# A change to a kernel

A Trainium2 kernel in raw Bass. Each change is traced through the code before it is run; then its result is given, and at the end why.

## The inputs

From the reference program:

~~~python
kernel_name = 'mk_gnn_resnorm_d4_gnn_r8_f4ad85'
~~~

The reference program's inputs, by name, type and shape:

~~~text
x: float32 [1250, 512]
src: int32 [40000]
dst: int32 [40000]
edge_attr_32: float32 [40000, 32]
edge_attr_4: float32 [40000, 4]
edge_attr_96: float32 [40000, 96]
L0_gnn_W1: float32 [608, 1024]
L0_gnn_b1: float32 [1024]
L0_gnn_W2: float32 [1024, 1024]
L0_gnn_b2: float32 [1024]
L0_gnn_W3: float32 [1024, 512]
L0_gnn_b3: float32 [512]
L0_gnn_gamma: float32 [512]
L0_gnn_beta: float32 [512]
L1_gnn_W_pre0: float32 [128, 128]
L1_gnn_b_pre0: float32 [128]
L1_gnn_W_pre1: float32 [128, 128]
L1_gnn_W_nd0: float32 [128, 128]
L1_gnn_b_nd0: float32 [128]
L1_gnn_W_nd1: float32 [128, 128]
L1_gnn_W_g1: float32 [256, 256]
L1_gnn_b_g1: float32 [256]
L1_gnn_W_g2: float32 [256, 256]
L1_gnn_b_g2: float32 [256]
L1_gnn_W_f1: float32 [32, 32]
L1_gnn_W_f2: float32 [32, 512]
L1_gnn_W_s1: float32 [384, 32]
L1_gnn_W_s2: float32 [32, 512]
L1_gnn_W_o0: float32 [128, 128]
L1_gnn_b_o0: float32 [128]
L1_gnn_W_o1: float32 [128, 128]
L2_gnn_W_l: float32 [512, 512]
L2_gnn_b_l: float32 [512]
L2_gnn_W_r: float32 [512, 512]
L2_gnn_gamma: float32 [512]
L2_gnn_beta: float32 [512]
L3_gnn_Wq: float32 [2, 512, 512]
L3_gnn_bq: float32 [2, 512]
L3_gnn_Wk: float32 [2, 512, 512]
L3_gnn_Wv: float32 [2, 512, 512]
L3_gnn_Wo: float32 [2, 512, 512]
L3_gnn_bo: float32 [2, 512]
L3_gnn_W1: float32 [2, 256, 512]
L3_gnn_b1: float32 [2, 256]
L3_gnn_W2: float32 [2, 512, 256]
L3_gnn_b2: float32 [2, 512]
L3_gnn_g1: float32 [2, 512]
L3_gnn_beta1: float32 [2, 512]
L3_gnn_g2: float32 [2, 512]
L3_gnn_beta2: float32 [2, 512]
L3_gnn_ln_g: float32 [512]
L3_gnn_ln_b: float32 [512]
~~~

## The kernel

This version passes the check below. Parts that the changes do not touch are left out, as marked.

~~~python
from contextlib import ExitStack
import concourse.bass as bass
from concourse import mybir
P = 128
NODES, EDGES, D = 1250, 40000, 512
TILES = -(-NODES // P)
COLS = TILES * P
LAST = NODES - (TILES - 1) * P
SUB = 4
GROUP = SUB * P
GROUPS = (EDGES + TILES * (GROUP - 1)) // GROUP
GROUPS += -GROUPS % 4
EP = 125
EF = EDGES // EP
SLOTS = 4
CHUNK = 16
EA96, EA32, EA4 = 96, 32, 4
C_OTHER, C_KEY, REC = 132, 133, 136
# ... lines 19 to 27 left out
I32 = mybir.dt.int32
# ... lines 29 to 31 left out
class Steps:
    def __init__(self, engine, sem, base=0):
        self.engine, self.sem, self.base, self.n = engine, sem, base, 0
    def done(self, ins):
        ins.then_inc(self.sem, 1)
        self.n += 1
    def settle(self):
        self.engine.wait_ge(self.sem, self.base + self.n)
# ... lines 40 to 48 left out
def sort_edges(k):
    nc, a = k.nc, k.a
    with ExitStack() as ctx:
# ... lines 52 to 64 left out
        before = sb("before", [EP, EP])
# ... lines 66 to 82 left out
        hot = [sb(f"other_hot{b}", [EP, COLS], BF16) for b in range(4)]
# ... lines 84 to 95 left out
        hot_ready, hot_used, sums_out = k.sem("hot_ready"), k.sem("hot_used"), k.sem("sums_out")
# ... lines 97 to 107 left out
        with nc.Block() as block:
            @block.sync
            def _(sp):
# ... lines 111 to 113 left out
                sp.dma_start(k.records.rearrange("(g p t) c -> p g (t c)", p=P, t=SUB),
                             blank[:].rearrange("p t c -> p (t c)")[:, None, :]
                             .broadcast_to([P, GROUPS, SUB * REC])).then_inc(blanked, 16)
# ... lines 117 to 119 left out
                def fetch(b, i, first, last):
                    at = bass.ds((2 * i + b) * CHUNK, CHUNK)
# ... lines 122 to 124 left out
                    sp.dma_start(stage[b][:, :, 0:EA96], ea96[:, at]).then_inc(features_in[b], 16)
                    sp.dma_start(stage[b][:, :, EA96:EA96 + EA32], ea32[:, at]).then_inc(features_in[b], 16)
                    sp.dma_start(stage[b][:, :, EA96 + EA32:C_OTHER], ea4[:, at]).then_inc(features_in[b], 16)
                chunks(sp, fetch)
            @block.gpsimd
            def _(pool):
# ... lines 131 to 146 left out
                def scatter(b, i, first, last):
                    pool.wait_ge(staged[b], 2 * i + 2)
                    pool.wait_ge(blanked, 16)
                    pool.sem_inc(k.pool_ready, 1)
# ... lines 151 to 156 left out
            def _(pe):
# ... lines 158 to 161 left out
                def add_up(b, i, first, last):
                    pe.wait_ge(split_dve, 2 * (2 * i + b) + 2)
                    for f in range(CHUNK):
                        pe.wait_ge(hot_ready, (2 * i + b) * CHUNK + f + 1)
# ... lines 166 to 186 left out
            def _(dve):
# ... lines 188 to 192 left out
                v.memset(blank[:, :, C_KEY:C_KEY + 1], -1.0).then_inc(blank_ready, 1)
# ... lines 194 to 238 left out
                def fill(b, i, first, last):
                    n = 2 * i + b
                    at = bass.ds(n * CHUNK, CHUNK)
# ... lines 242 to 245 left out
                    v.tensor_copy(stage[b][:, :, C_OTHER:C_OTHER + 1].bitcast(I32),
                                  other_i[:, at].unsqueeze(2)).then_inc(staged[b], 1)
                    v.tensor_copy(stage[b][:, :, C_KEY:C_KEY + 1], local[:, at].unsqueeze(2)).then_inc(staged[b], 1)
                    v.tensor_copy(other_c[b][:], other_f[:, at]).then_inc(picked, 1)
# ... lines 250 to 254 left out
                    for f in range(CHUNK):
                        if not (first and b == 0 and f < 4):
                            dve.wait_ge(hot_used, n * CHUNK + f - 3)
                        v.tensor_scalar(hot[f % 4][:], k.node[0:EP, :], other_c[b][:, f:f + 1], None,
                                        ALU.is_equal).then_inc(hot_ready, 1)
                chunks(dve, fill)
def count_edges(k):
    nc = k.nc
    with ExitStack() as ctx:
# ... lines 264 to 266 left out
        record = [sb(f"record{b}", [P, SUB, REC]) for b in range(2)]
# ... lines 268 to 271 left out
        rec_in = [k.sem(f"rec_in{b}") for b in range(2)]
# ... lines 273 to 280 left out
        with nc.Block() as block:
            @block.sync
            def _(sp):
# ... lines 284 to 286 left out
                for b in range(2):
                    sp.dma_start(record[b][:], view[b]).then_inc(rec_in[b], 16)
                with sp.Fori(1, GROUPS // 2) as i:
                    for b in range(2):
                        sp.wait_ge(tile_counted, i * 2 * SUB + (b - 1) * SUB)
                        sp.dma_start(record[b][:], k.records[bass.ds(i * 2 * GROUP + b * GROUP, GROUP), :]
                                     .rearrange("(p t) c -> p t c", p=P)).then_inc(rec_in[b], 16)
# ... lines 294 to 297 left out
            def _(pool):
                nc.gpsimd.memset(counts[:], 0.0).then_inc(cleared, 1)
                def one_hots(b):
                    nc.gpsimd.tensor_copy(src_f[b][:], record[b][:, :, C_OTHER].bitcast(I32)).then_inc(src_float, 1)
                    for t in range(SUB):
                        last = nc.gpsimd.tensor_scalar(to_b[b][:, t], k.lane[:], record[b][:, t, C_KEY:C_KEY + 1], None, ALU.is_equal)
                    last.then_inc(targets_hot, 1)
                for b in range(2):
                    pool.wait_ge(rec_in[b], 16)
                    one_hots(b)
                with pool.Fori(1, GROUPS // 2) as i:
                    for b in range(2):
                        pool.wait_ge(rec_in[b], i * 16 + 16)
                        pool.sem_inc(k.pool_ready, 1)
# ... lines 312 to 330 left out
            def _(dve):
                v = nc.vector
                dve.wait_ge(cleared, 1)
                def add(b, g):
# ... lines 335 to 337 left out
                    v.tensor_tensor(here, here, ps[b].rearrange("p c n -> p (c n)")[:, 0:COLS],
                                    ALU.add).then_inc(group_added, 1)
                def hot(b, i, first):
                    dve.wait_ge(src_float, i * 2 + b + 1)
                    for t in range(SUB):
# ... lines 343 to 345 left out
                        v.tensor_scalar(frm[t % 2][:], k.node[:], src_f[b][:, t:t + 1], None,
                                        ALU.is_equal).then_inc(source_hot, 1)
# ... lines 348 to 432 left out
        for i, (x, w, at) in enumerate(ts):
# ... lines 434 to 437 left out
def normalize(k, mean_of, x, pieces, width, scale=None, shift=None, plus=None, before=None, needs=()):
    nc = k.nc
    chunks = [(c, min(BANK, mean_of - c)) for c in range(0, mean_of, BANK)]
    with ExitStack() as ctx:
# ... lines 442 to 446 left out
        with nc.Block() as block:
# ... lines 448 to 452 left out
            def _(dve):
# ... lines 454 to 467 left out
                v.tensor_scalar(mv[:, :, 1], mv[:, :, 1], EPS, None, ALU.add).then_inc(k.variances, 1)
# ... lines 469 to 529 left out
        normalize(k, D, k.x, TILES, D, before=keep)
# ... lines 531 to 539 left out
def tensor_nodes(k, ctx):
# ... lines 541 to 549 left out
    with ExitStack() as ctx:
# ... lines 551 to 612 left out
        k.tables = k.sem("tables")
        rest2 = sb("rest2", [P, TILES, 384])
        with nc.Block() as block:
            @block.sync
            def _(sp):
                sp.dma_start(k.p1_d.rearrange("(t p) c -> p t c", p=P), p1[:, :, 0:384]).then_inc(k.tables, 16)
                sp.wait_ge(k.tables, 16)
# ... lines 620 to 630 left out
        with nc.Block() as block:
# ... lines 632 to 636 left out
            def _(dve):
# ... lines 638 to 642 left out
                v.tensor_tensor(n1[:], hid[:, 0], hid[:, 1], ALU.add)
                st.done(v.tensor_tensor(gate[:], xp[:, 3], xp[:, 3], ALU.mult))
                st.settle()
                st.done(v.tensor_tensor(n1[:], n1[:], gate[:], ALU.add))
        sig = sb("sig", [P, 2, COLS])
        features_out(k, 2, lambda j: [(wg1[:, 0, j * P:(j + 1) * P], xp[:, 0]), (wg1[:, 1, j * P:(j + 1) * P], n1[:])],
                     lambda act, j, at, ps: add_bias(k, act, hid[:, j, at], ps, bg1[:, j:j + 1]))
        s5, s6 = k.sem("sigmoid_done"), k.sem("silu_done")
        with nc.Block() as block:
# ... lines 652 to 655 left out
            def _(dve):
                dve.wait_ge(s5, 1)
                nc.vector.tensor_tensor(hid[:], hid[:], sig[:], ALU.mult).then_inc(s6, 1)
        g0 = sig[:, 0]
        features_out(k, 2, lambda j: [(wg2[:, i, j * P:(j + 1) * P], hid[:, i]) for i in range(2)],
                     lambda act, j, at, ps: add_bias(k, act, (gate if j else g0)[:, at], ps, bg2[:, j:j + 1]))
        s7 = k.sem("gated")
        with nc.Block() as block:
            @block.vector
            def _(dve):
                nc.vector.tensor_tensor(xp[:, 1:4], xp[:, 1:4], gate[:][:, None, :].broadcast_to([P, 3, COLS]),
                                        ALU.mult).then_inc(s7, 1)
# ... lines 668 to 671 left out
        with nc.Block() as block:
            @block.sync
            def _(sp):
                sp.dma_start(k.xs_d.rearrange("(t p) c -> p t c", p=P), xs[:]).then_inc(k.tables, 16)
                sp.wait_ge(k.tables, 32)
# ... lines 677 to 691 left out
class Turn:
    def __init__(self, rnd, slot, slots, count):
        self.round, self.slot = rnd + slot // slots, slot % slots
        self.g = self.round * slots + self.slot
        self.count = count
        self.fixed = isinstance(rnd, int)
        self.two = self.slot % 2
    def exists(self):
        return not self.fixed or 0 <= self.g < self.count
    def reaches(self, g):
        return not self.fixed or self.g >= g
def in_turn(engine, step, ahead, behind, slots, count, peeled):
    def at(rnd, slot):
        step(lambda d: Turn(rnd, slot + d, slots, count))
    for g in range(-ahead, peeled * slots):
        at(0, g)
    with engine.Fori(peeled, count // slots - 1) as i:
        for slot in range(slots):
            at(i, slot)
    for g in range(count - slots, count + behind):
        at(0, g)
def over_groups(engine, step, ahead, behind):
    in_turn(engine, step, ahead, behind, SLOTS, GROUPS, 2)
def over_tiles(engine, step, ahead, behind):
    in_turn(engine, step, ahead, behind, 2, TILES, 1)
def edge_hidden(k):
    nc = k.nc
    with ExitStack() as ctx:
        def sb(name, shape, dt=F32):
            return ctx.enter_context(nc.sbuf_tensor(name, shape, dt))
        record = [sb(f"rec_h{b}", [P, SUB, REC]) for b in range(SLOTS)]
        source = [sb(f"source{b}", [P, SUB, 384]) for b in range(SLOTS)]
        hot = [sb(f"hot{b}", [P, SUB, P], BF16) for b in range(2)]
# ... lines 725 to 731 left out
        parts = [sb(f"parts{b}", [64, 3, GROUP], BF16) for b in range(SLOTS)]
        half = sb("half", [64, 1])
        rec_in = [k.sem(f"h_rec_in{b}") for b in range(SLOTS)]
        source_in = [k.sem(f"h_source_in{b}") for b in range(SLOTS)]
        stored = [k.sem(f"h_stored{b}") for b in range(SLOTS)]
        hot_ready, flipped, hot_copied = k.sem("h_hot"), k.sem("h_flipped"), k.sem("h_hot_copied")
# ... lines 738 to 749 left out
        with nc.Block() as block:
            @block.sync
            def _(sp):
                def fetch(n):
                    if n.reaches(SLOTS):
                        sp.wait_ge(flipped, n.g - SLOTS + 1)
                        sp.sem_inc(k.sp_ready, 1)
                        sp.wait_ge(source_in[n.slot], 64 * n.round)
                    sp.dma_start(record[n.slot][:], k.records[bass.ds(n.g * GROUP, GROUP), :]
                                 .rearrange("(p t) c -> p t c", p=P)).then_inc(rec_in[n.slot], 16)
                def store(n):
                    sp.wait_ge(cast, 2 * n.g + 2)
                    sp.sem_inc(k.sp_ready, 1)
                    sp.wait_ge(rest_out, 2 * n.g + 2)
                    for blk, part in enumerate((2, 0, 1, 0)):
                        sp.dma_start(k.stack_d[bass.ds(n.g * 256 + blk * 64, 64), :],
                                     parts[n.slot][:, part]).then_inc(stored[n.slot], 16)
                def step(near):
                    if near(3).exists():
                        fetch(near(3))
                    if near(-3).exists():
                        store(near(-3))
                over_groups(sp, step, 3, 3)
            @block.gpsimd
            def _(pool):
                nc.gpsimd.memset(half[:], 0.5).then_inc(halved, 1)
                def gather(near):
                    n = near(0)
                    pool.wait_ge(rec_in[n.slot], 16 * n.round + 16)
                    if n.reaches(SLOTS):
                        pool.wait_ge(multiplied, (n.g - SLOTS + 1) * SUB)
                    pool.wait_ge(k.tables, 32)
                    pool.sem_inc(k.pool_ready, 1)
                    for t in range(SUB):
                        nc.gpsimd.indirect_dma_start(
                            source[n.slot][:, t, :], None, k.p1_d[:, :],
                            bass.IndirectOffsetOnAxis(ap=record[n.slot][:, t, C_OTHER:C_OTHER + 1].bitcast(I32), axis=0)
                        ).then_inc(source_in[n.slot], 16)
                over_groups(pool, gather, 0, 0)
            @block.tensor
            def _(pe):
                def flips(n):
                    pe.wait_ge(hot_ready, n.g + 1)
                    if n.reaches(1):
                        pe.wait_ge(hot_copied, n.g)
                        pe.wait_ge(attr_copied, n.g)
                    for t in range(SUB):
                        nc.tensor.transpose(ps_hot[:, t * P:(t + 1) * P], hot[n.two][:, t], k.ident_b[:])
                    for t in range(SUB):
                        last = nc.tensor.transpose(ps_attr[:, t * P:(t + 1) * P], record[n.slot][:, t, EA96:EA96 + EA32],
                                                   k.ident[:])
                    last.then_inc(flipped, 1)
                def target(n, row_tile, t):
                    if n.reaches(1) or t >= 2:
                        pe.wait_ge(multiplied, n.g * SUB + t - 1)
                    for j in range(3):
                        last = nc.tensor.matmul(ps_target[t % 2], hot_t[n.two][:, t * P:(t + 1) * P],
                                                k.p1_parts[:, bass.ds(row_tile * (3 * 384) + j * 384, 384)],
                                                start=j == 0, stop=j == 2)
                    last.then_inc(target_out, 1)
                def ip_flips(n):
                    pe.wait_ge(summed, n.g * SUB + SUB)
                    if n.reaches(1):
                        pe.wait_ge(ip_copied, n.g)
                    for t in range(SUB):
                        last = nc.tensor.transpose(ps_ip[:, t * P:(t + 1) * P], ip[n.two][:, t], k.ident[:])
                    last.then_inc(ip_flipped, 1)
                def begin_hidden(n, row_tile):
                    pe.wait_ge(attr_copied, n.g + 1)
                    if n.reaches(2):
                        pe.wait_ge(hidden_out, n.g - 1)
                    nc.tensor.matmul(ps_hid[n.two], k.hid_f[:], attr_t[n.two][:], start=True, stop=False)
                    for j in range(3):
                        last = nc.tensor.matmul(ps_hid[n.two], k.ph_parts[:, bass.ds(row_tile * (3 * P) + j * P, P)],
                                                hot_t[n.two][:], start=False, stop=False)
                    last.then_inc(begun, 1)
                def end_hidden(n):
                    pe.wait_ge(ip_copied, n.g + 1)
                    nc.tensor.matmul(ps_hid[n.two], k.hid_s[:], ip_t[:], start=False, stop=True).then_inc(hidden_in, 1)
                def step(near):
                    here, ahead, behind = near(0), near(1), near(-1)
                    if here.exists():
                        pe.wait_ge(hot_copied, here.g + 1)
                        row_tile = pe.value_load(k.group_tile[0:1, bass.ds(here.g, 1)], min_val=0, max_val=TILES - 1)
                        target(here, row_tile, 0)
                        target(here, row_tile, 1)
                    if behind.exists():
                        ip_flips(behind)
                    if ahead.exists():
                        flips(ahead)
                    if here.exists():
                        target(here, row_tile, 2)
                    if behind.exists():
                        end_hidden(behind)
                    if here.exists():
                        target(here, row_tile, 3)
                        begin_hidden(here, row_tile)
                over_groups(pe, step, 1, 1)
            @block.scalar
            def _(act):
# ... lines 850 to 852 left out
                def soften(n):
                    act.wait_ge(hidden_in, n.g + 1)
                    if n.reaches(1):
                        act.wait_ge(hidden_out, n.g)
                    s.activation(size[:], ps_hid[n.two][0:64], ACT.Abs).then_inc(soft, 1)
# ... lines 858 to 861 left out
                def copy_ip(n):
                    act.wait_ge(ip_flipped, n.g + 1)
                    if n.reaches(1):
                        act.wait_ge(hidden_in, n.g)
                    s.activation(ip_t[:], ps_ip, ACT.Copy).then_inc(ip_copied, 1)
                def cast_part(n, j):
                    if j == 0:
                        act.wait_ge(hidden_out, n.g + 1)
                        if n.reaches(SLOTS):
                            act.wait_ge(stored[n.slot], 64 * n.round)
# ... lines 872 to 874 left out
                def copy_hot(n):
                    act.wait_ge(flipped, n.g + 1)
                    if n.reaches(2):
                        act.wait_ge(begun, n.g - 1)
                    s.activation(hot_t[n.two][:], ps_hot, ACT.Copy).then_inc(hot_copied, 1)
                def copy_attr(n):
                    s.activation(attr_t[n.two][:], ps_attr, ACT.Copy).then_inc(attr_copied, 1)
                def step(near):
                    ahead, behind, last = near(1), near(-1), near(-2)
                    if last.exists():
                        soften(last)
                    if behind.exists():
                        copy_ip(behind)
                    if ahead.exists():
                        copy_hot(ahead)
                    if last.exists():
                        cast_part(last, 0)
                    if ahead.exists():
                        copy_attr(ahead)
                    if last.exists():
                        cast_part(last, 1)
                over_groups(act, step, 1, 2)
            @block.vector
            def _(dve):
                v = nc.vector
                def one_hots(n):
                    dve.wait_ge(rec_in[n.slot], 16 * n.round + 16)
                    if n.reaches(2):
                        dve.wait_ge(flipped, n.g - 1)
                    for t in range(SUB):
                        last = v.tensor_scalar(hot[n.two][:, t], k.lane[:], record[n.slot][:, t, C_KEY:C_KEY + 1], None,
                                               ALU.is_equal)
                    last.then_inc(hot_ready, 1)
                def multiply(n, t):
                    e = n.g * SUB + t
                    if t == 0:
                        dve.wait_ge(source_in[n.slot], 64 * n.round + 64)
                    dve.wait_ge(target_out, e + 1)
                    if n.reaches(1) or t >= 2:
                        dve.wait_ge(summed, e - 1)
                    v.tensor_tensor(prod[t % 2][:], ps_target[t % 2].rearrange("p (m u) -> p m u", m=3),
                                    source[n.slot][:, t].rearrange("p (m u) -> p m u", m=3),
                                    ALU.mult).then_inc(multiplied, 1)
                def sum_up(n, t):
                    e = n.g * SUB + t
                    if t == 0 and n.reaches(2):
                        dve.wait_ge(ip_flipped, n.g - 1)
                    dve.wait_ge(multiplied, e + 1)
                    v.tensor_reduce(ip[n.two][:, t], prod[t % 2][:].rearrange("p m u -> p u m"), AX.X,
                                    ALU.add).then_inc(summed, 1)
                def join(n):
                    dve.wait_ge(soft, 3 * n.g + 3)
                    if n.reaches(1):
                        dve.wait_ge(rest_out, 2 * n.g)
                    v.scalar_tensor_tensor(hidden[:], ps_hid[n.two][0:64], 0.0, size[:], ALU.max, ALU.add
# ... lines 930 to 936 left out
                def step(near):
                    here, ahead, last = near(0), near(1), near(-2)
                    if ahead.exists():
                        one_hots(ahead)
                    if here.exists():
                        multiply(here, 0)
                        multiply(here, 1)
                        sum_up(here, 0)
                    if last.exists():
                        join(last)
                    if here.exists():
                        sum_up(here, 1)
                        multiply(here, 2)
                        multiply(here, 3)
                    if last.exists():
                        take_off(last, 0)
                    if here.exists():
                        sum_up(here, 2)
                        sum_up(here, 3)
                    if last.exists():
                        take_off(last, 1)
                over_groups(dve, step, 1, 2)
def edge_messages(k, summed_x):
    nc = k.nc
    with ExitStack() as ctx:
        def sb(name, shape, dt=F32):
            return ctx.enter_context(nc.sbuf_tensor(name, shape, dt))
        record = [sb(f"rec_m{b}", [P, SUB, REC]) for b in range(SLOTS)]
        source = [sb(f"xsrc{b}", [P, SUB, D]) for b in range(SLOTS)]
        stack = [sb(f"stack{b}", [P, 2, GROUP], BF16) for b in range(SLOTS)]
        hot = [sb(f"mhot{b}", [P, SUB, P]) for b in range(2)]
        left = [sb(f"left{b}", [P, 4, P]) for b in range(2)]
        w = [sb(f"weights{b}", [P, 4, P]) for b in range(2)]
        z = [sb(f"z{b}", [P, P]) for b in range(2)]
        vz = [sb(f"vz{b}", [P, P]) for b in range(2)]
        message = [sb(f"message{t}", [P, 4, P]) for t in range(SUB)]
        second = [sb(f"second{t}", [P, 3, P]) for t in range(SUB)]
        rec_in = [k.sem(f"m_rec_in{b}") for b in range(SLOTS)]
        stack_in = [k.sem(f"m_stack_in{b}") for b in range(SLOTS)]
        source_in = [k.sem(f"m_source_in{b}") for b in range(SLOTS)]
        cleared, hot_ready, weights_in, left_out = k.sem("m_cleared"), k.sem("m_hot"), k.sem("m_weights"), k.sem("m_left")
        work, message_ready, sent = k.sem("m_work"), k.sem("m_ready"), k.sem("m_sent")
        outer_done, added = k.sem("m_outer"), k.sem("m_added")
        z_begun, v_ready, second_ready = k.sem("m_z_begun"), k.sem("m_v_ready"), k.sem("m_second_ready")
        ps_f = [k.psum[:, b].rearrange("p (q u) -> p q u", q=4) for b in range(2)]
        ps_s = [k.psum[:, 2 + b].rearrange("p (q u) -> p q u", q=4) for b in range(2)]
        ps_sum = [k.psum[:, 4 + b] for b in range(2)]
        SH = EA96 + EA32
        WORK = 5
        def at(near, t):
            return near(t // SUB), t % SUB
        with nc.Block() as block:
            @block.sync
            def _(sp):
                for b in range(SLOTS):
                    sp.wait_ge(k.stored[b], GROUPS // SLOTS * 64)
                def fetch(near):
                    n = near(2)
                    if not n.exists():
                        return
                    if n.reaches(SLOTS):
                        sp.wait_ge(sent, (n.g - SLOTS + 1) * SUB)
                        sp.sem_inc(k.sp_ready, 1)
                        sp.wait_ge(source_in[n.slot], 64 * n.round)
                    sp.dma_start(record[n.slot][:], k.records[bass.ds(n.g * GROUP, GROUP), :]
                                 .rearrange("(p t) c -> p t c", p=P)).then_inc(rec_in[n.slot], 16)
                    for blk in range(4):
                        sp.dma_start(stack[n.slot][32 * blk:32 * blk + 32],
                                     k.stack_d[bass.ds(n.g * 256 + blk * 64, 64), :]
                                     .rearrange("(s r) c -> r s c", s=2)).then_inc(stack_in[n.slot], 16)
                over_groups(sp, fetch, 2, 0)
# ... lines 1008 to 1038 stand in the diff
                    e = n.g * SUB + t
                    if t == 0:
                        pe.wait_ge(stack_in[n.slot], 64 * n.round + 64)
                    if n.reaches(1) or t >= 2:
                        pe.wait_ge(outer_done, e - 1)
                    for ps, kind in ((ps_f, 0), (ps_s, 1)):
                        for j in range(2):
                            last = nc.tensor.matmul(ps[t % 2].rearrange("p q u -> p (q u)"),
                                                    stack[n.slot][:, kind, t * P:(t + 1) * P], k.mix[:, kind, j],
                                                    start=j == 0, stop=j == 1)
# ... lines 1049 to 1058 stand in the diff
                    pe.wait_ge(second_ready, e + 1)
                    nc.tensor.matmul(ps_sum[n.two][:, P:D], hot[n.two][:, t], second[t][:].rearrange("p q u -> p (q u)"),
                                     start=False, stop=t == SUB - 1).then_inc(sent, 1)
                def step(near):
# ... lines 1063 to 1070 stand in the diff
                def left_factor(n, t):
                    e = n.g * SUB + t
                    if t == 0:
                        act.wait_ge(rec_in[n.slot], 16 * n.round + 16)
                    act.wait_ge(weights_in, e + 1)
                    if n.reaches(1) or t >= 2:
                        act.wait_ge(outer_done, e - 1)
                    nc.scalar.activation(left[t % 2][:, 0:4:2], ps_f[t % 2][:, 0:4:2], ACT.Copy,
                                         scale=record[n.slot][:, t, SH:SH + 1]).then_inc(left_out, 1)
                    nc.scalar.activation(left[t % 2][:, 1:4:2], ps_f[t % 2][:, 1:4:2], ACT.Copy).then_inc(left_out, 1)
                def begin_z(n, t):
                    e = n.g * SUB + t
                    if t == 0:
                        act.wait_ge(source_in[n.slot], 64 * n.round + 64)
                    if n.reaches(1) or t >= 2:
                        act.wait_ge(message_ready, e - 1)
                    nc.scalar.activation(z[t % 2][:], source[n.slot][:, t, P:2 * P], ACT.Copy,
                                         scale=record[n.slot][:, t, SH + 1:SH + 2]).then_inc(z_begun, 1)
                def second_part(n, t):
                    e = n.g * SUB + t
                    act.wait_ge(v_ready, e + 1)
                    if n.reaches(1):
                        act.wait_ge(sent, e - SUB + 1)
                    for m in range(3):
                        last = nc.scalar.activation(second[t][:, m], vz[t % 2][:], ACT.Copy,
                                                    scale=record[n.slot][:, t, SH + 1 + m:SH + 2 + m])
                    last.then_inc(second_ready, 1)
                def step(near):
                    for t in range(SUB):
                        if at(near, t + 1)[0].exists():
                            left_factor(*at(near, t + 1))
                            begin_z(*at(near, t + 1))
                        if near(0).exists():
                            second_part(near(0), t)
                over_groups(act, step, 1, 0)
            @block.vector
            def _(dve):
                v = nc.vector
                dve.wait_ge(cleared, 1)
                def tile(n, t):
                    e = n.g * SUB + t
                    st = Steps(dve, work, e * WORK)
# ... lines 1113 to 1137 stand in the diff
                    dve.wait_ge(sent, n.g * SUB + SUB)
                    if n.reaches(1):
                        dve.wait_ge(added, n.g)
                    nt = dve.value_load(k.group_tile[0:1, bass.ds(n.g, 1)], min_val=0, max_val=TILES - 1)
                    here = summed_x[:, bass.ds(nt * D, D)]
                    v.tensor_tensor(here, here, ps_sum[n.two], ALU.add).then_inc(added, 1)
                def step(near):
                    for t in range(SUB):
                        if near(0).exists():
# ... lines 1147 to 1153 stand in the diff
    nc, a = k.nc, k.a
    with ExitStack() as ctx:
        def sb(name, shape, dt=F32):
            return ctx.enter_context(nc.sbuf_tensor(name, shape, dt))
        wo0, wo1, bo0 = sb("wo0", [P, P]), sb("wo1", [P, P]), sb("bo0", [1, P])
        own = sb("own", [P, TILES * D])
        zt = sb("zt", [P, 4, COLS])
        y = sb("y1", [P, TILES, D])
        loaded, joined = k.sem("out_loaded"), k.sem("own_joined")
        n = load(k, loaded, [(own[:].rearrange("p (t c) -> p t c", c=D), k.xs_d.rearrange("(t p) c -> p t c", p=P)),
                             (wo0[:], a["L1_gnn_W_o0"]), (wo1[:], a["L1_gnn_W_o1"]), (bo0[:], row_of(a["L1_gnn_b_o0"]))])
        with nc.Block() as block:
            @block.vector
            def _(dve):
                dve.wait_ge(loaded, n)
                nc.vector.tensor_tensor(own[:], own[:], summed_x[:], ALU.add).then_inc(joined, 1)
        flip(k, TILES, (lambda t, j: own[:, t * D + j * P:t * D + j * P + P], 4),
             lambda j, w, t: zt[:, j:j + w, t * P:(t + 1) * P], [(loaded, n)])
        def finish(act, t, ps):
            copy_to(k, act, y[:, t, 0:P], ps[:, 0:P])
            return copy_to(k, act, y[:, t, P:D].rearrange("p (u m) -> p m u", m=3),
                           ps[:, P:D].rearrange("p (m u) -> p m u", m=3))
        rows_out(k, lambda t: [(zt[:, 0, t * P:(t + 1) * P], wo0[:], slice(0, P)), (k.ones[0:1, :], bo0[:], slice(0, P))]
                 + [(zt[:, 1 + m, t * P:(t + 1) * P], wo1[:], slice((1 + m) * P, (2 + m) * P)) for m in range(3)],
                 finish)
        def residual(v, st):
            st.done(v.scalar_tensor_tensor(k.x[:].rearrange("p t d -> p (t d)"), k.x[:].rearrange("p t d -> p (t d)"), 2.0,
                                           y[:].rearrange("p t d -> p (t d)"), ALU.mult, ALU.add))
        normalize(k, D, k.x, TILES, D, before=residual)
def mean_layer(k):
    nc, a = k.nc, k.a
    with ExitStack() as ctx:
        def sb(name, shape, dt=F32):
            return ctx.enter_context(nc.sbuf_tensor(name, shape, dt))
        wl, wr = sb("wl", [P, 4, D]), sb("wr", [P, 4, D])
        bl, g, be = sb("bl", [P, 4]), sb("g2", [P, 4]), sb("be2", [P, 4])
        mean_t = sb("mean_t", [P, 4, COLS])
        inv = sb("inv", [P, TILES])
        loaded, loaded_c, degree = k.sem("mean_loaded"), k.sem("counts_in"), k.sem("degree")
        with ExitStack() as inner:
            mean = inner.enter_context(nc.sbuf_tensor("mean", [P, TILES, D], F32))
            ct = inner.enter_context(nc.sbuf_tensor("ct", [P, TILES, COLS], F32))
            with ExitStack() as inmost:
                c = inmost.enter_context(nc.sbuf_tensor("c", [P, TILES, COLS], F32))
                nl = load(k, loaded_c, [(ct[:].rearrange("p t s -> p (t s)"), k.counts_d[:, :])])
# ... lines 1199 to 1203 left out
                with nc.Block() as block:
# ... lines 1205 to 1209 left out
                    def _(dve):
                        st = Steps(dve, degree)
                        st.done(nc.vector.tensor_reduce(inv[:], c[:], AX.X, ALU.add))
                        st.settle()
                        st.done(nc.vector.tensor_scalar(inv[:], inv[:], 1.0, None, ALU.max))
                        st.settle()
                        st.done(nc.vector.reciprocal(inv[:], inv[:]))
                        st.settle()
            def finish(act, t, ps):
                if act:
                    return nc.scalar.activation(mean[:, t], ps, ACT.Copy, scale=inv[:, t:t + 1])
                return nc.vector.tensor_scalar(mean[:, t], ps, inv[:, t:t + 1], None, ALU.mult)
# ... lines 1222 to 1227 left out
        features_out(k, 4, lambda j: [(wl[:, i, j * P:(j + 1) * P], mean_t[:, i]) for i in range(4)]
                     + [(wr[:, i, j * P:(j + 1) * P], xt[:, i]) for i in range(4)],
                     lambda act, j, at, ps: add_bias(k, act, h[:, j, at], ps, bl[:, j:j + 1], relu=True), [(loaded, n)])
        normalize(k, NODES, h, 4, COLS, scale=g, shift=be)
        join_rows(k, h)
def join_rows(k, h, scale=None, shift=None):
    with ExitStack() as ctx:
# ... lines 1235 to 1243 left out
        def residual(v, st):
            st.done(v.tensor_tensor(k.x[:], k.x[:], rows[:], ALU.add))
        normalize(k, D, k.x, TILES, D, before=residual)
def attention(k, qt, kt, vr, agg):
    nc = k.nc
    with ExitStack() as ctx:
# ... lines 1250 to 1270 left out
        def heads(step):
            def tile(near):
                for h in range(HEADS):
                    step(lambda d: (near((h + d) // HEADS), (h + d) % HEADS))
            return tile
        with nc.Block() as block:
            @block.sync
            def _(sp):
                def fetch(near):
                    n = near(1)
                    if n.exists():
                        if n.reaches(2):
                            sp.wait_ge(weighed, (n.g - 1) * HEADS)
                            sp.wait_ge(far_ready, n.g - 1)
                        sp.dma_start(c[n.two][:], k.by_target_d[:, bass.ds(n.g * COLS, COLS)]).then_inc(c_in[n.two], 16)
                over_tiles(sp, fetch, 1, 0)
            @block.gpsimd
            def _(pool):
                def prepare(near):
                    n = near(1)
                    if n.exists():
                        if n.reaches(2):
                            pool.wait_ge(masked, (n.g - 1) * HEADS)
                            pool.sem_inc(k.pool_ready, 1)
                        nc.gpsimd.tensor_copy(q[n.two][:], qt[:, :, bass.ds(n.g * P, P)]).then_inc(q_in, 1)
                        pool.wait_ge(c_in[n.two], n.round * 16 + 16)
                        pool.sem_inc(k.pool_ready, 1)
                        nc.gpsimd.tensor_scalar(far[n.two][:], c[n.two][:], 0.0, FAR, ALU.is_equal, ALU.mult
# ... lines 1299 to 1301 left out
            def _(pe):
                def score(n, h):
# ... lines 1304 to 1306 left out
                    if n.reaches(1) or h >= 1:
                        pe.wait_ge(masked, e)
                    rows = slice(DH * (h % 2), DH * (h % 2) + DH)
                    for c0, cw in CHUNKS:
                        last = nc.tensor.matmul(ps_s[:, c0:c0 + cw], q[n.two][rows, h // 2], kt[rows, h // 2, c0:c0 + cw],
                                                start=True, stop=True)
                    last.then_inc(scored, 1)
                def turn(n, h):
                    e = n.g * HEADS + h
                    pe.wait_ge(weighed, e + 1)
                    if n.reaches(1) or h >= 1:
# ... lines 1318 to 1321 left out
                def mix(n, h):
                    e = n.g * HEADS + h
                    pe.wait_ge(turned_out, e + 1)
                    if n.reaches(1) or h >= 2:
# ... lines 1326 to 1330 left out
                def step(head):
                    if head(1)[0].exists():
                        score(*head(1))
                    if head(-1)[0].exists():
                        mix(*head(-1))
                    if head(0)[0].exists():
                        turn(*head(0))
                over_tiles(pe, heads(step), 1, 1)
            @block.scalar
            def _(act):
# ... lines 1341 to 1343 left out
                def turn(n, h):
                    e = n.g * HEADS + h
                    act.wait_ge(turned, e + 1)
                    if n.reaches(1) or h >= 2:
# ... lines 1348 to 1350 left out
                def step(head):
                    if head(1)[0].exists():
                        raise_(*head(1))
                    if head(0)[0].exists():
                        turn(*head(0))
                over_tiles(act, heads(step), 1, 0)
            @block.vector
            def _(dve):
                v = nc.vector
                def mask(n, h):
# ... lines 1361 to 1364 left out
                    if n.reaches(1) or h >= 2:
                        dve.wait_ge(weighed, e - 1)
                    if n.reaches(1) or h >= 4:
                        dve.wait_ge(written, e - 3)
                    dve.sem_inc(k.dve_ready, 1)
                    v.tensor_tensor_reduce(out=s[h % 2][:], in0=ps_s[:, 0:COLS], in1=far[n.two][:], scale=1.0,
                                           scalar=2 * FAR, op0=ALU.add, op1=ALU.max,
                                           accum_out=top[h % 4][:, 0:1]).then_inc(masked, 1)
                    dve.wait_ge(masked, e + 1)
                    v.tensor_scalar(top[h % 4][:, 1:2], top[h % 4][:, 0:1], -1.0, None, ALU.mult).then_inc(negated, 1)
                def weigh(n, h):
                    e = n.g * HEADS + h
                    dve.wait_ge(raised, e + 1)
                    if n.reaches(1) or h >= 2:
                        dve.wait_ge(turned, e - 1)
                    v.tensor_tensor_reduce(out=p[h % 2][:], in0=s[h % 2][:], in1=c[n.two][:], scale=1.0, scalar=0.0,
                                           op0=ALU.mult, op1=ALU.add, accum_out=top[h % 4][:, 2:3]).then_inc(weighed, 1)
                def invert(n, h):
                    e = n.g * HEADS + h
                    dve.wait_ge(weighed, e + 1)
                    v.tensor_scalar(top[h % 4][:, 3:4], top[h % 4][:, 2:3], 1e-16, None, ALU.add).then_inc(inverted, 1)
                    dve.wait_ge(inverted, 2 * e + 1)
                    v.reciprocal(top[h % 4][:, 3:4], top[h % 4][:, 3:4]).then_inc(inverted, 1)
                def write(n, h):
# ... lines 1389 to 1391 left out
                    v.tensor_scalar(agg[:, bass.ds(n.g * D + h * DH, DH)], ps_o[h % 2], top[h % 4][:, 3:4], None,
                                    ALU.mult).then_inc(written, 1)
                def step(head):
                    if head(0)[0].exists():
                        weigh(*head(0))
                    if head(1)[0].exists():
                        mask(*head(1))
                    if head(0)[0].exists():
                        invert(*head(0))
                    if head(-1)[0].exists():
                        write(*head(-1))
                over_tiles(dve, heads(step), 1, 1)
def attention_layers(k):
    nc, a = k.nc, k.a
    with ExitStack() as ctx:
# ... lines 1407 to 1424 left out
        for layer in range(2):
# ... lines 1426 to 1432 left out
            with nc.Block() as block:
                @block.vector
                def _(dve):
                    dve.wait_ge(loaded, nl)
                    nc.vector.tensor_scalar(small["bq"][:], small["bq"][:], DH ** -0.5, None, ALU.mult).then_inc(scaled, 1)
            with ExitStack() as inner:
                with ExitStack() as inmost:
# ... lines 1440 to 1442 left out
                    def scaled_q(act, j, at, ps):
                        if act:
                            return nc.scalar.activation(qt[:, j, at], ps, ACT.Identity, bias=small["bq"][:, j:j + 1],
                                                        scale=DH ** -0.5)
                        return nc.vector.tensor_scalar(qt[:, j, at], ps, DH ** -0.5, small["bq"][:, j:j + 1], ALU.mult, ALU.add)
                    features_out(k, 4, lambda j: [(wq[:, i, j * P:(j + 1) * P], xt[:, i]) for i in range(4)], scaled_q,
                                 [(loaded, nl)])
                    features_out(k, 4, lambda j: [(wk[:, i, j * P:(j + 1) * P], xt[:, i]) for i in range(4)],
                                 lambda act, j, at, ps: copy_to(k, act, kt[:, j, at], ps))
# ... lines 1452 to 1463 left out
                features_out(k, 4, lambda j: [(wo[:, i, j * P:(j + 1) * P], at_[:, i]) for i in range(4)],
                             lambda act, j, at, ps: add_bias(k, act, new[:, j, at], ps, small["bo"][:, j:j + 1]))
                def plus(v, st):
                    st.done(v.tensor_tensor(xt[:], xt[:], new[:], ALU.add))
# ... lines 1468 to 1470 left out
                features_out(k, 2, lambda j: [(w1[:, i, j * P:(j + 1) * P], xt[:, i]) for i in range(4)],
                             lambda act, j, at, ps: add_bias(k, act, ff[:, j, at], ps, small["b1"][:, j:j + 1], relu=True))
                features_out(k, 4, lambda j: [(w2[:, i, j * P:(j + 1) * P], ff[:, i]) for i in range(2)],
                             lambda act, j, at, ps: add_bias(k, act, new[:, j, at], ps, small["b2"][:, j:j + 1]))
# ... lines 1475 to 1483 left out
def program(nc, a, out, stop=99):
    with ExitStack() as ctx:
# ... lines 1486 to 1489 left out
        k.lane = k.keep("lane", [P, P], F16)
# ... lines 1491 to 1493 left out
        k.group_tile = k.keep("group_tile_i", [P, GROUPS], I32)
# ... lines 1495 to 1502 left out
        k.xs_d = nc.dram_tensor("xs_d", [COLS, D], F32).ap()
# ... lines 1504 to 1507 left out
        k.pool_ready, k.dve_ready, k.sp_ready = k.sem("pool_ready"), k.sem("dve_ready"), k.sem("sp_ready")
# ... lines 1509 to 1552 left out
        with ExitStack() as tensor_layer:
# ... lines 1554 to 1559 left out
            if stop == 4:
                d = k.sem("w")
                with nc.Block() as block:
                    @block.sync
                    def _(sp):
                        for b in range(SLOTS):
                            sp.wait_ge(k.stored[b], GROUPS // SLOTS * 64)
# ... lines 1567 to 1612 left out
~~~

## The check

Each version is built for the chip and then run in the instruction-level simulator with its race detector on. The run must end, and the outputs must be finite and agree with the reference within bounds. A version can fail by a data race, a semaphore race, a deadlock, NaN or inf, wrong values, a read of memory that it has not written, or a refusal by the build. The simulator fills memory that was never written with NaN and refuses most reads of bytes that still belong to an earlier tile.

## Change 1, to the kernel above

~~~diff
--- before.py
+++ after.py
@@ -1008,31 +1008,42 @@
             @block.gpsimd
             def _(pool):
                 nc.gpsimd.memset(summed_x[:], 0.0).then_inc(cleared, 1)
-                def gather(n):
-                    pool.wait_ge(rec_in[n.slot], 16 * n.round + 16)
-                    if n.reaches(SLOTS):
-                        pool.wait_ge(message_ready, (n.g - SLOTS + 1) * SUB)
-                    pool.wait_ge(k.tables, 32)
-                    pool.sem_inc(k.pool_ready, 1)
+                def gather(n, t):
+                    if t == 0:
+                        pool.wait_ge(rec_in[n.slot], 16 * n.round + 16)
+                        if n.reaches(SLOTS):
+                            pool.wait_ge(message_ready, (n.g - SLOTS + 1) * SUB)
+                            pool.wait_ge(v_ready, (n.g - SLOTS + 1) * SUB)
+                        pool.wait_ge(k.tables, 32)
+                        pool.sem_inc(k.pool_ready, 1)
+                    nc.gpsimd.indirect_dma_start(
+                        source[n.slot][:, t, :], None, k.xs_d[:, :],
+                        bass.IndirectOffsetOnAxis(ap=record[n.slot][:, t, C_OTHER:C_OTHER + 1].bitcast(I32), axis=0)
+                    ).then_inc(source_in[n.slot], 16)
+                def one_hot(n, t):
+                    if n.reaches(2):
+                        pool.wait_ge(sent, (n.g - 2) * SUB + t + 1)
+                        pool.sem_inc(k.pool_ready, 1)
+                    nc.gpsimd.tensor_scalar(hot[n.two][:, t], k.lane[:], record[n.slot][:, t, C_KEY:C_KEY + 1],
+                                            None, ALU.is_equal).then_inc(hot_ready, 1)
+                def scalar_message(n, t):
+                    e = n.g * SUB + t
+                    if t == 0:
+                        pool.wait_ge(source_in[n.slot], 64 * n.round + 64)
+                    pool.wait_ge(outer_done, e + 1)
+                    if n.reaches(1) or t >= 2:
+                        pool.wait_ge(second_ready, e - 1)
+                    nc.gpsimd.tensor_tensor(vz[t % 2][:], w[t % 2][:, 1], source[n.slot][:, t, 0:P],
+                                            ALU.mult).then_inc(v_ready, 1)
+                def step(near):
                     for t in range(SUB):
-                        nc.gpsimd.indirect_dma_start(
-                            source[n.slot][:, t, :], None, k.xs_d[:, :],
-                            bass.IndirectOffsetOnAxis(ap=record[n.slot][:, t, C_OTHER:C_OTHER + 1].bitcast(I32), axis=0)
-                        ).then_inc(source_in[n.slot], 16)
-                def one_hots(n):
-                    if n.reaches(2):
-                        pool.wait_ge(sent, (n.g - 1) * SUB)
-                        pool.sem_inc(k.pool_ready, 1)
-                    for t in range(SUB):
-                        last = nc.gpsimd.tensor_scalar(hot[n.two][:, t], k.lane[:], record[n.slot][:, t, C_KEY:C_KEY + 1],
-                                                       None, ALU.is_equal)
-                    last.then_inc(hot_ready, 1)
-                def step(near):
-                    if near(1).exists():
-                        gather(near(1))
-                    if near(0).exists():
-                        one_hots(near(0))
-                over_groups(pool, step, 1, 0)
+                        if near(2).exists():
+                            gather(near(2), t)
+                        if near(1).exists():
+                            one_hot(near(1), t)
+                        if near(0).exists():
+                            scalar_message(near(0), t)
+                over_groups(pool, step, 2, 0)
             @block.tensor
             def _(pe):
                 def mix(n, t):
@@ -1049,10 +1060,9 @@
                     last.then_inc(weights_in, 1)
                 def send(n, t):
                     e = n.g * SUB + t
-                    if t == 0:
-                        pe.wait_ge(hot_ready, n.g + 1)
-                        if n.reaches(2):
-                            pe.wait_ge(added, n.g - 1)
+                    pe.wait_ge(hot_ready, e + 1)
+                    if t == 0 and n.reaches(2):
+                        pe.wait_ge(added, n.g - 1)
                     pe.wait_ge(message_ready, e + 1)
                     nc.tensor.matmul(ps_sum[n.two], hot[n.two][:, t], message[t][:].rearrange("p q u -> p (q u)"),
                                      start=t == 0, stop=False)
@@ -1063,8 +1073,8 @@
                     for t in range(SUB):
                         if at(near, t + 1)[0].exists():
                             mix(*at(near, t + 1))
-                        if at(near, t - 1)[0].exists():
-                            send(*at(near, t - 1))
+                        if at(near, t - 2)[0].exists():
+                            send(*at(near, t - 2))
                 over_groups(pe, step, 1, 1)
             @block.scalar
             def _(act):
@@ -1113,25 +1123,23 @@
                     x0 = source[n.slot][:, t, 0:P]
                     x1 = source[n.slot][:, t, P:D].rearrange("p (m u) -> p m u", m=3)
                     sh = [record[n.slot][:, t, SH + 1 + m:SH + 2 + m] for m in range(3)]
-                    wt, zt, vt, mt = w[t % 2], z[t % 2], vz[t % 2], message[t]
+                    wt, zt, mt = w[t % 2], z[t % 2], message[t]
                     if n.reaches(1) or t >= 2:
                         dve.wait_ge(message_ready, e - 1)
-                        dve.wait_ge(second_ready, e - 1)
+                        dve.wait_ge(v_ready, e - 1)
                     dve.wait_ge(left_out, 2 * e + 2)
                     v.tensor_tensor(wt[:], left[t % 2][:], ps_s[t % 2], ALU.mult).then_inc(outer_done, 1)
                     dve.wait_ge(z_begun, e + 1)
                     st.done(v.scalar_tensor_tensor(zt[:], x1[:, 1], sh[1], zt[:], ALU.mult, ALU.add))
-                    dve.wait_ge(outer_done, e + 1)
-                    v.tensor_tensor(vt[:], wt[:, 1], x0, ALU.mult).then_inc(v_ready, 1)
-                    st.settle()
-                    st.done(v.scalar_tensor_tensor(zt[:], x1[:, 2], sh[2], zt[:], ALU.mult, ALU.add))
                     if n.reaches(1):
                         dve.wait_ge(sent, e - SUB + 1)
+                    dve.wait_ge(outer_done, e + 1)
                     st.done(v.tensor_tensor(mt[:, 0], wt[:, 0], x0, ALU.mult))
-                    dve.wait_ge(work, e * WORK + 2)
+                    dve.wait_ge(work, e * WORK + 1)
+                    st.done(v.scalar_tensor_tensor(zt[:], x1[:, 2], sh[2], zt[:], ALU.mult, ALU.add))
+                    st.done(v.tensor_tensor(mt[:, 1:4], x1, wt[:, 2:3].broadcast_to([P, 3, P]), ALU.mult))
+                    dve.wait_ge(work, e * WORK + 3)
                     st.done(v.tensor_tensor(zt[:], zt[:], wt[:, 3], ALU.mult))
-                    st.done(v.tensor_tensor(mt[:, 1:4], x1, wt[:, 2:3].broadcast_to([P, 3, P]), ALU.mult))
-                    dve.wait_ge(work, e * WORK + 4)
                     v.tensor_tensor(mt[:, 0], mt[:, 0], zt[:], ALU.add).then_inc(message_ready, 1)
                     assert st.n == WORK
                 def add(n):
@@ -1147,7 +1155,7 @@
                             if t == 0:
                                 dve.wait_ge(source_in[near(0).slot], 64 * near(0).round + 64)
                             tile(near(0), t)
-                        if t == 1 and near(-1).exists():
+                        if t == 2 and near(-1).exists():
                             add(near(-1))
                 over_groups(dve, step, 0, 1)
 def tensor_output(k, summed_x, xs_in):
~~~

### Trace

1. The diff, hunk by hunk.
 - Pool: `gather`, `one_hot` and `scalar_message` now run per tile, with a lead of two groups for gathers. They touch `source`, `hot`, `vz`, `w`, and semaphores `source_in`, `hot_ready`, `v_ready`, `second_ready`, `outer_done`, `sent`.
 - PE `send`: waits `hot_ready` at `e + 1` instead of `n.g + 1`; banks 4 and 5 (`ps_sum`).
 - PE `step`: `send` trails by two tiles (`t - 2`).
 - DVE `tile`: the `vz` product leaves; `zt`, `mt`, `wt` operations are reordered with new `work` thresholds.
 - DVE `step`: `add` moves from `t == 1` to `t == 2`.

2. Does a gather overwrite live rows? For group 4, slot 0, Pool waits `message_ready` 4 and `v_ready` 4, each `(4 - 4 + 1) * 4`. DVE reads of group 0's `x0` and `x1` precede its fourth message. Pool's own `x0` reads are behind `v_ready`. ACT's `begin_z` read is consumed by DVE through `z_begun` before that message. The new row is available through `pool.wait_ge(source_in[n.slot], 64 * n.round + 64)`. The four DMAs of one round give exactly 64, and a next round in that slot starts after these readers. Closed by the two waits in `gather`.

3. Is the `record` slot valid for Pool? `one_hot(near(1), t)` reads a group whose `rec_in` was waited for one step earlier in `gather(near(2), 0)`; group 0 is gathered in the lead step g = -2 and its one-hots follow at g = -1. Replacement by SP waits `sent` at `(g - 3) * 4`. That count covers the matmuls of group g-4, and those follow its one-hots and `second_ready`. The offset reads of the gather are covered by `source_in[n.slot], 64 * n.round`. Closed.

4. `hot` has two slots of four tiles. For group 2, t = 0, Pool waits `sent` 1, which is the second matmul of tile e = 0. The first matmul of that tile precedes it; the Trainium skill's TensorE page states that MATMULs complete in program order. `hot_ready` is now incremented once per tile, and `send` waits `e + 1`, so unit and threshold agree. Pool writes the count alone. Closed.

5. `vz` and `w`. At e = 2, `scalar_message` waits `second_ready` 1, so ACT has read `vz[0]` of e = 0; it waits `outer_done` 3, so `w[0]` holds tile 2. DVE at e = 2 waits `v_ready` 1 before rewriting `w[0]`, so Pool's read of tile 0 is over. ACT reads `vz` after `v_ready` `e + 1`. Operands are SBUF only, legal for GpSimd, and `lane`, `hot`, `record` keep their old roles. Closed.

6. Can the new order hang? At e, Pool's one-hot for the next group waits `sent` e - 3, that is tile e - 4. PE issues it in iteration e - 2, after `mix(e - 1)`, which needs `outer_done` e - 2, tile e - 3. Its `second_ready` e - 3 needs Pool's `v_ready` e - 3 from an earlier Pool iteration. No cycle.
 DVE `add(near(-1))` after tile 4n + 2 waits for tile 4n - 1 to be sent. PE issues that at iteration 4n + 1, after `mix(4n + 2)`, which needs `outer_done` 4n + 1, given by tile 4n. That lies before the add in DVE's order. Closed.

7. Trip ends for PE. At g = -1 only t = 3 reaches group 0, giving `mix(0, 0)`. At g = GROUPS, t = 0 and 1 send slots 2 and 3 of the last group; t = 2 and 3 name a group that does not exist. All sends happen, and the trailing DVE step at g = GROUPS makes the last add. `ps_sum` two-group reuse still has `added`, `n.g - 1`. Closed.

8. DVE `tile`, new order with WORK = 5, e = 0, base 0. The counted operations are:
 - 1: `zt` += x1[1]·sh[1]
 - 2: `mt[:, 0]` = wt[0]·x0
 - wait `work` ≥ 1
 - 3: `zt` += x1[2]·sh[2]
 - 4: `mt[:, 1:4]`
 - wait `work` ≥ 3
 - 5: `st.done(v.tensor_tensor(zt[:], zt[:], wt[:, 3], ALU.mult))`
 - then `v.tensor_tensor(mt[:, 0], mt[:, 0], zt[:], ALU.add).then_inc(message_ready, 1)`

 `assert st.n == WORK` holds with 5. The wait for 1 covers the first `zt` before operation 3 reads it, and the wait for 3 covers operations 2 and 3 before the multiply.

9. Is `zt` from operation 5 complete when the final add reads it? The removed `dve.wait_ge(work, e * WORK + 4)` did this earlier: the multiply was then operation 4 and `mt[:, 1:4]` operation 5. Now the multiply is operation 5, so the threshold would have to be 5, yet no wait stands between operation 5 and the add. The last wait, for 3, was issued before operation 5. At e = 0 that means an add reading `z[0]` while the multiply one instruction earlier may still be writing it. At e = 6 the base is 30: the wait is for 33, the multiply raises `work` to 35, and nothing waits for 35 before the add.

10. Could DVE's own order close this? The queue is in order, but the Trainium skill's VectorE page warns that the pipeline DRAIN does not make a same-engine read-after-write safe without a semaphore. It reports that the tail of a tile just written was read stale, and that one intervening DVE operation or a semaphore removes it. Here there is neither: the multiply and the add are adjacent. The old form had both the operation between and the wait. So the read is unordered with the write on every tile, and no branch skips it.

11. Remaining places. `mt[:, 1:4]` reads `wt[:, 2]` after `outer_done` `e + 1`, and overwriting `message[t]` follows `sent`, `e - SUB + 1`. `message_ready` follows operation 4 on the same in-order engine, with two later instructions. Nothing else opens.

12. Ranking: the semaphores balance and no wait cycle was found, so a hang or semaphore race is less likely. The unguarded `zt` read is present on every schedule, beginning with the first tile, ahead of any numeric comparison. The forecast is a data race on `z[t % 2]` between the multiply and the final add on the vector engine.

Verdict before the run: it fails with a data race (chance of passing: 4 in 100).

### Result

The version failed with a data race.

~~~text
RaceCondition: Single-core race (core 0)
READ(z0) without proper synchronization with prior op WRITE(z0) which is DVE instruction #2420, but this READ is only synchronized with DVE instructions through #2418.
Prior Instruction I-9683 : DVE TensorTensor wait:S[m_work]>=3 out=[dt.float32@z0_set:[[128, 128], [1, 128]]] in=[dt.float32@z0_set:[[128, 128], [1, 128]], dt.float32@weights0_set+384:[[512, 128], [1, 128]]] op=AluOpType.mult  update:S[m_work]++1
Current Instruction I-9684 : DVE TensorTensor out=[dt.float32@message0_set:[[512, 128], [1, 128]]] in=[dt.float32@message0_set:[[512, 128], [1, 128]], dt.float32@z0_set:[[128, 128], [1, 128]]] op=AluOpType.add  update:S[m_ready]++1
~~~

## Trying a fix

Steps 9 and 10 found this. The message's WRITE(z0), I-9683, is the multiply, fifth `work` increment of tile 0; the READ, I-9684, is the final add. Synchronization through #2418 ends at counted operation 3, matching `S[m_work]>=3`; the multiply is #2420. The add needs a wait for `work` at `e * WORK + 5`.

~~~diff
--- before.py
+++ after.py
@@ -1141,4 +1141,5 @@
                     dve.wait_ge(work, e * WORK + 3)
                     st.done(v.tensor_tensor(zt[:], zt[:], wt[:, 3], ALU.mult))
+                    dve.wait_ge(work, e * WORK + 5)
                     v.tensor_tensor(mt[:, 0], mt[:, 0], zt[:], ALU.add).then_inc(message_ready, 1)
                     assert st.n == WORK
~~~

The new wait counts all five `work` increments of the tile, all issued before it on the same engine, so it orders the add behind the multiply and cannot deadlock by itself. `WORK` stays 5 and the bases of later tiles are unchanged. The remaining risk is a fault hidden by this early stop, in the new Pool steps or in the loop rounds; their thresholds recount consistently, so passing is likely. Chance of passing: 88 in 100.

The patched version passed the check.

The run confirms that the wait for `e * WORK + 5` closes the race and that no second fault stood behind it in the simulator; the patched version was not run on a chip. This is a cure and takes back no line of the change. No other printed place shows the same slip.

## Why change 1 failed

On the vector engine, a read right after the write it depends on needs an explicit drain or a wait that proves the write complete, such as one that counts the write or a later compute instruction of that engine. The message reports that the add has no such wait behind the multiply, and the Trainium skill's VectorE page warns that the pipeline DRAIN does not make such a read safe. Before the change, the multiply was operation 4, the `mt[:, 1:4]` product followed it, and `dve.wait_ge(work, e * WORK + 4)` stood before the add. One stale read measured on that page was a copy of a tile's tail, while this one takes all of `zt`; whether stale values would appear on a chip is open.

The trace in hindsight. The forecast before the run was right. Steps 8 and 9 decided it: they numbered the five counted operations and found the last wait too low and too early. Step 10 closed the escape through queue order. Those deciding steps hold.

The pass settles, in the simulator only, the doubts closed in steps 2 to 7: the per-tile Pool work, the `send` lag of two tiles and the later `add` all stay in the patched version, which differs from the failing one by a single wait in DVE `tile`. The trace named no second fault, and none showed.

To carry over. When counted operations on one engine are reordered, renumber them and check that each wait's threshold reaches the producer and that the wait stands between that producer and its reader. A matching total such as `assert st.n == WORK` does not show this.
